# A change to a kernel

A Trainium2 kernel in raw Bass. Each change is traced through the code before it is run; then its result is given, and at the end why.

## The inputs

From the reference program:

~~~python
kernel_name = 'mk_sandwich_d1_jaxref_r4_ac2704'
_drawn_inputs = setup_inputs
def setup_inputs(seed: int=0):
    np.random.seed(seed)
    _w = jnp.asarray
    def _L0_attn_setup():
        import jax, jax.numpy as jnp
        import numpy as np
        DIM = 256
        HEADS = 16
        EPS = 1e-12
        key = jax.random.key(seed)
        ks = jax.random.split(key, 6)
        b, n, dim, h = (2, 512, DIM, HEADS)
        x = jax.random.normal(ks[0], (b, n, dim), dtype=jnp.float32)
        w_qkv = jax.random.normal(ks[1], (3 * dim, dim), dtype=jnp.float32) / np.sqrt(dim)
        w_out = jax.random.normal(ks[2], (dim, dim), dtype=jnp.float32) / np.sqrt(dim)
        b_out = jax.random.normal(ks[3], (dim,), dtype=jnp.float32) * 0.02
        norm_g = jnp.ones((1, h, 1, 1), dtype=jnp.float32)
        norm_b = jnp.zeros((1, h, 1, 1), dtype=jnp.float32)
        return {'x': x, 'w_qkv': w_qkv, 'w_out': w_out, 'b_out': b_out, 'norm_g': norm_g, 'norm_b': norm_b}
    _L0_attn_in = _L0_attn_setup()
    def _L0_ffn_setup():
        import jax, jax.numpy as jnp
        import numpy as np
        B, SEQ, DIM = (2, 1024, 256)
        E, S = (8, 128)
        HID = 4 * DIM
        SCALE = DIM ** 0.5
        def rmsnorm(x, gamma):
            n = jnp.linalg.norm(x, axis=-1, keepdims=True)
            return x / jnp.maximum(n, 1e-12) * SCALE * gamma
        key = jax.random.key(seed)
        ks = jax.random.split(key, 4)
        w_init = lambda k, shape: jax.random.normal(k, shape, dtype=jnp.float32) * 0.02
        return {'x': jax.random.normal(ks[0], (B, SEQ, DIM), dtype=jnp.float32), 'norm_gamma': jnp.ones((DIM,), jnp.float32), 'slot_norm_gamma': jnp.ones((DIM,), jnp.float32), 'slot_embeds': jax.random.normal(ks[1], (E, S, DIM), dtype=jnp.float32), 'w1': w_init(ks[2], (E, DIM, HID)), 'b1': jnp.zeros((E, HID), jnp.float32), 'w2': w_init(ks[3], (E, HID, DIM)), 'b2': jnp.zeros((E, DIM), jnp.float32)}
    _L0_ffn_in = _L0_ffn_setup()
    _d = {'L0_attn_x': _L0_attn_in['x'], 'L0_attn_w_qkv': _L0_attn_in['w_qkv'], 'L0_attn_w_out': _L0_attn_in['w_out'], 'L0_attn_b_out': _L0_attn_in['b_out'], 'L0_attn_norm_g': _L0_attn_in['norm_g'], 'L0_attn_norm_b': _L0_attn_in['norm_b'], 'L0_ffn_norm_gamma': _L0_ffn_in['norm_gamma'], 'L0_ffn_slot_norm_gamma': _L0_ffn_in['slot_norm_gamma'], 'L0_ffn_slot_embeds': _L0_ffn_in['slot_embeds'], 'L0_ffn_w1': _L0_ffn_in['w1'], 'L0_ffn_b1': _L0_ffn_in['b1'], 'L0_ffn_w2': _L0_ffn_in['w2'], 'L0_ffn_b2': _L0_ffn_in['b2']}
    _x0 = _d['L0_attn_x']
    _d['L0_attn_x'] = jax.random.normal(jax.random.fold_in(jax.random.key(seed), 1), (8, 512, 256), dtype=_x0.dtype)
    del _x0
    return _d
def setup_inputs(seed=0):
    import zlib
    import numpy as np
    out = dict(_drawn_inputs(seed))
    spreads = {'L0_attn_norm_g': (1.0, 0.2),
     'L0_attn_norm_b': (0.0, 0.1),
     'L0_ffn_norm_gamma': (1.0, 0.2),
     'L0_ffn_slot_norm_gamma': (1.0, 0.2),
     'L0_ffn_b1': (0.0, 0.1),
     'L0_ffn_b2': (0.0, 0.1)}
    factors = {'L0_attn_b_out': 4.533}
    for name, (base, spread) in spreads.items():
        noise = np.random.default_rng([zlib.crc32(name.encode()), seed]).standard_normal(out[name].shape)
        drawn = base * np.exp(spread * noise) if base else spread * noise
        out[name] = jnp.asarray(drawn.astype(out[name].dtype))
    for name, factor in factors.items():
        out[name] = (out[name] * factor).astype(out[name].dtype)
    return out
~~~

## The kernel

This version passes the check below. Parts that the changes do not touch are left out, as marked.

~~~python
from contextlib import ExitStack
import concourse.bass as bass
from concourse import mybir
from concourse.bass import ds
F32 = mybir.dt.float32
F32R = mybir.dt.float32r
ALU = mybir.AluOpType
ACT = mybir.ActivationFunctionType
AX = mybir.AxisListType
def attention_then_soft_moe(nc, x, wqkv_t, wout_t, bout, norm_g, norm_b, gamma, slot_gamma,
                            slots_in, w1, b1, w2, b2, identity, head_mask, head_pick, out):
    P = 128
    B, N, D = x.shape
    E, _, HID = w1.shape
    S = slots_in.shape[1]
    NT = N // P
    KD = D // P
    KH = HID // P
    HALVES = 2
    EH = E // HALVES
# ... lines 21 to 39 left out
    with ExitStack() as ctx:
# ... lines 41 to 46 left out
        ident = sb("ident", [P, P])
# ... lines 48 to 50 left out
        zero_col = sb("zero_col", [P, 1])
# ... lines 52 to 67 left out
        both = ctx.enter_context(ExitStack())
# ... lines 69 to 81 left out
        with ExitStack() as scope:
# ... lines 83 to 100 left out
            xn = sb("xn", [P, NT, D])
            xn_r = sb("xn_r", [P, 2, NT, D], F32R)
            xnT_r = sb("xnT_r", [P, 2, KD, N], F32R)
# ... lines 104 to 109 left out
            mask = sb("mask", [P, P])
# ... lines 111 to 120 left out
            heads = sb("heads", [P, KD, 2, P])
# ... lines 122 to 127 left out
        with ExitStack() as scope:
            sb = sb_in(scope)
            disp_r = [sb("disp_r0", [P, 2, NT, EH * S], F32R)]
            disp = sb("disp", [P, RING, N])
            y_r = sb("y_r", [P, 2, NT, D], F32R)
            disp_r.append(sb("disp_r1", [P, 2, NT, EH * S], F32R))
# ... lines 134 to 166 left out
        bank = [ctx.enter_context(nc.psum_tensor(f"bank{i}", [P, 512], F32)) for i in range(8)]
# ... lines 168 to 202 left out
        half_normed = sem("half_normed")
        half_hi = sem("half_hi")
        half_split = sem("half_split")
# ... lines 206 to 210 left out
        xn_ready = sem("xn_ready")
        xn_hi = sem("xn_hi")
        xn_split = sem("xn_split")
        xnT_in_psum = sem("xnT_in_psum")
        xnT_hi = sem("xnT_hi")
        xnT_split = sem("xnT_split")
        gram_in_psum = sem("gram_in_psum")
        gram_hi = sem("gram_hi")
        gram_split = sem("gram_split")
# ... lines 220 to 224 left out
        heads_ready = sem("heads_ready")
# ... lines 226 to 304 left out
        N_WARM = 11
        PAIRS = B // 2
        ROUND_AT = [4, 6, 10, 12]
        REST_AT = [5, 7, 12, 14]
        SUM_AT, MEAN_AT, CENTRE_AT = (3, 4), 5, (6, 8)
        BEGUN = 3
        OUT_ROW_AT = [(B - 3, 3), (B - 3, 5), (B - 2, 1), (B - 2, 3), (B - 2, 5), (B - 1, 1), (B - 1, 3), (B - 1, 5)]
        def attention_finished(eng):
            eng.wait_ge(proj_ready, B)
            eng.wait_ge(snT_ready, KD * HALVES)
        def last_front_finished(eng):
            eng.wait_ge(heads_in_psum, B)
# ... lines 317 to 322 stand in the diff
            return disp0[:, m % RING // 2, m % 2, :] if is_batch(b, 0) else disp[:, m % RING, :]
        def dispatch_cols(b, m):
            return [(neg_max0 if is_batch(b, 0) else neg_max)[:, m:m + 1],
                    (z_disp0 if is_batch(b, 0) else z_disp)[:, m:m + 1],
                    (rz_disp0 if is_batch(b, 0) else rz_disp)[:, m:m + 1]]
        def weights_finished(eng):
            eng.wait_ge(slots_ready, B * HALVES * KD)
            eng.wait_ge(comb_exp, B * E)
            for r in range(RING):
                eng.wait_ge(comb_stored[r], 16 * B * E // RING)
        def experts_finished(eng):
            eng.wait_ge(eo_steps, E * HALVES * KH)
# ... lines 335 to 346 left out
        def rest_of_eo(eng, b, u, h):
# ... lines 348 to 351 left out
            es = slice(h * EH, (h + 1) * EH)
            eng.tensor_tensor(eo_r[u][:, 1, es, 0:D], eo_rows(b)[:, es], eo_r[u][:, 0, es, 0:D].bitcast(F32),
                              ALU.subtract).then_inc(eor_split[h], 1)
# ... lines 355 to 358 left out
        def _(sp):
# ... lines 360 to 364 left out
            sp.dma_start(ident[:], identity).then_inc(ident_loaded, 16)
# ... lines 366 to 372 left out
            sp.dma_start(mask[:], head_mask).then_inc(consts_loaded, 16)
# ... lines 374 to 474 left out
        def _(pool):
            for k in range(KD):
                pool.wait_ge(wout_summed, k + 1)
                nc.gpsimd.tensor_scalar(woutT[:, k, :], woutT[:, k, :], w_mean[:, k:k + 1], None, ALU.subtract)\
                    .then_inc(wout_centred, 1)
            pool.wait_ge(bout_summed, 1)
            nc.gpsimd.tensor_scalar(bout_bc[:], bout_bc[:], b_mean[:], None, ALU.subtract).then_inc(bout_centred, 1)
            pool.wait_ge(se_step, 4)
            for h in range(HALVES):
                for n in range(h * EH, (h + 1) * EH):
                    last = nc.gpsimd.tensor_scalar(se[:, n, :], se[:, n, :], se_scale[:, n:n + 1], 1.0,
                                                   ALU.mult, ALU.mult)
                last.then_inc(se_normed, 1)
            def normalise_dispatch(b, m):
                pool.wait_ge(disp_inv, b * E + m + 1)
                alone(pool)
                nc.gpsimd.tensor_scalar(dispatch(b, m), dispatch(b, m), dispatch_cols(b, m)[2], 1.0,
                                        ALU.mult, ALU.mult).then_inc(disp_normed, 1)
            def rest_of_y(b, k):
# ... lines 494 to 496 left out
                nc.gpsimd.tensor_tensor(y_r[:, 1, :, cols], y_of(b)[:, :, cols], y_r[:, 0, :, cols].bitcast(F32),
                                        ALU.subtract).then_inc(y_split, 1)
            def centre_out_rows(j):
                pool.wait_ge(w2_summed, j + 1)
                nc.gpsimd.tensor_scalar(w2_raw[:, j, :], w2_raw[:, j, :], w2_mean[:, j:j + 1], None, ALU.subtract)\
                    .then_inc(w2_centred, 1)
            def weights_of(b, centre=False):
                for m in range(E):
                    if m in (4, 6):
                        rest_of_y(b, m // 2 - 2)
                    normalise_dispatch(b, m)
                    if centre and (b, m) in OUT_ROW_AT:
                        centre_out_rows(OUT_ROW_AT.index((b, m)))
            weights_of(0)
            with pool.Fori(1, B - 3) as b:
                weights_of(b)
            for b in range(B - 3, B):
                weights_of(b, centre=True)
        @block.tensor
# ... lines 516 to 538 stand in the diff
                        if first and m == 0 and n == len(steps) // 2:
                            pe.wait_ge(xn_split, 1)
                        last = pe.matmul(bank[2][:, m * D:(m + 1) * D], xn_r[:, i, t, m * P:(m + 1) * P],
                                         xn_r[:, j, t, :], start=(n == 0), stop=(n == len(steps) - 1))
                last.then_inc(gram_in_psum, 1)
            def gram_times_k(b):
                pe.wait_ge(gram_split, b + 1)
                pe.wait_ge(wqkv_split, 2)
                pe.wait_ge(qT_ready, b * KD + 1)
                steps = [(k, i, j) for k in range(KD) for i, j in PASSES]
                for m in range(KD):
                    for n, (k, i, j) in enumerate(steps):
                        last = pe.matmul(bank[0][:, m * D:(m + 1) * D], gram_r[:, i, k, m * P:(m + 1) * P],
                                         wqkv_r[:, j, k, D:2 * D], start=(n == 0), stop=(n == len(steps) - 1))
                last.then_inc(gk_in_psum, 1)
            def head_products(b):
                pe.wait_ge(gk_split, b + 1)
                steps = [(k, i, j) for k in range(KD) for i, j in PASSES]
# ... lines 557 to 563 stand in the diff
            def value_sums(b):
                for h in range(KD):
                    for k in range(KD):
                        last = pe.matmul(bank[3][:, h:h + 1],
                                         wqkvT[:, k, 2 * D + h * P:2 * D + (h + 1) * P], xsum[:, k:k + 1],
                                         start=(k == 0), stop=(k == KD - 1))
                last.then_inc(sums_in_psum, 1)
            def queries(b):
                pe.wait_ge(xnT_split, b + 1)
                pe.wait_ge(wqkv_split, 1)
                steps = [(k, i, j) for k in range(KD) for i, j in PASSES]
                for h in range(KD):
                    for n, (k, i, j) in enumerate(steps):
                        last = pe.matmul(bank[h][:, :], wqkv_r[:, i, k, h * P:(h + 1) * P], xnT_r[:, j, k, :],
                                         start=(n == 0), stop=(n == len(steps) - 1))
                    last.then_inc(qT_in_psum, 1)
            def gram_times_q(b, first, second):
                pe.wait_ge(heads_ready, b + 1)
                if not first:
                    pe.wait_ge(oT_split, b)
                    pe.wait_ge(snT_ready, KD if second else KD * HALVES)
                for h in range(KD):
# ... lines 586 to 592 stand in the diff
                        at = (t % 2) * D + h * P
                        last = pe.matmul(bank[6 + t // 2][:, at:at + P], qT[:, h, t * P:(t + 1) * P],
                                         heads[:, h, 1, :], start=True, stop=True)
                last.then_inc(o_in_psum, 1)
            def norms(b):
                pe.wait_ge(qGq_ready, b + 1)
                for t in range(NT):
                    for h in range(KD):
                        at = (t * KD + h) * HPT
                        last = pe.matmul(bank[3][:, at:at + HPT], qGq[:, h, t * P:(t + 1) * P], head_sel[:],
                                         start=True, stop=True)
                last.then_inc(norm_in_psum, 1)
            def transpose_o(b):
                pe.wait_ge(o_scaled, b + 1)
                for h in range(KD):
                    for t in range(NT):
                        last = pe.transpose(bank[4 + h][:, t * P:(t + 1) * P], o_tok[:, t, h * P:(h + 1) * P], ident[:])
# ... lines 610 to 620 left out
            def transpose_slots(h):
                pe.wait_ge(se_normed, h + 1)
                pe.wait_ge(oT_split, h + 1)
                for k in range(KD):
                    for e in range(EH):
                        last = pe.transpose(bank[4 + k][:, e * S:(e + 1) * S],
                                            se[:, h * EH + e, k * P:(k + 1) * P], ident[:])
                    last.then_inc(seT_in_psum, 1)
            def attention(b, front=True, back=True, first_back=False, second_back=False, before_y=False):
                if front:
                    transpose_xn(b, not back)
                    gram_of_x(b, not back)
                if back:
                    gram_times_q(b - 1, first_back, second_back)
                    outputs(b - 1, first_back)
                    norms(b - 1)
                if front:
                    queries(b)
                if front:
                    gram_times_k(b)
                if back:
# ... lines 642 to 647 stand in the diff
                if back:
                    projection(b - 1)
            pe.wait_ge(se_step, 1)
            for _ in range(N_WARM):
                pe.matmul(bank[7][:, 0:P], ones_f[:], ones_f[:], start=True, stop=True)
            pe.wait_ge(ident_loaded, 16)
            attention(0, back=False)
            pe.wait_ge(consts_loaded, 16 * N_CONSTS)
            attention(1, first_back=True)
            transpose_slots(0)
            attention(2, second_back=True)
            transpose_slots(1)
            with pe.Fori(3, B - 1) as b:
                attention(b)
            def transpose_y(b, u, first=False, to=6):
# ... lines 663 to 667 left out
                for k in range(KD):
# ... lines 669 to 672 left out
                    for t in range(NT):
                        last = pe.transpose(bank[to + k][:, t * P:(t + 1) * P], y[:, u, t, k * P:(k + 1) * P], ident[:])
# ... lines 675 to 685 left out
            def transpose_dispatch(b, m, first=False):
# ... lines 687 to 689 left out
                for t in range(NT):
                    last = pe.transpose(bank[2 + m % 2][:, t * S:(t + 1) * S], dispatch(b, m)[:, t * P:(t + 1) * P],
                                        ident[:])
                last.then_inc(dispT_in_psum, 1)
            fill_steps = [(t, i, j) for t in range(NT) for i, j in PASSES]
            def fill_slots(b, h, k, part, first=False):
                if part == 0:
                    pe.wait_ge(disp_split, b * E + (h + 1) * EH)
# ... lines 698 to 707 left out
            def transpose_min(b, last=False):
# ... lines 709 to 711 left out
                for t in range(NT):
                    done = pe.transpose(bank[6][:, t * P:(t + 1) * P], run_min[:, t * P:(t + 1) * P], ident[:])
# ... lines 714 to 830 left out
            def combine(b, u, last=False):
# ... lines 832 to 836 left out
                for m, t in order:
                    if t == 0 and m % EH == 0:
                        pe.wait_ge(eor_split[m // EH], b + 1)
# ... lines 840 to 861 left out
        def _(sc):
            act_fn = nc.scalar.activation
            def square_slots(begin, end):
                sc.wait_ge(se_loaded, 16)
                for e in range(begin, end):
                    if e:
                        sc.wait_ge(se_squared, e)
                    act_fn(se_sq[:], se[:, e, :], ACT.Square, bias=zero_col[:], accum_out=se_sum[:, e:e + 1])\
                        .then_inc(se_squared, 1)
            def root_slots():
                sc.wait_ge(se_squared, E)
                act_fn(se_scale[:], se_sum[:], ACT.Sqrt, bias=zero_col[:]).then_inc(se_rooted, 1)
            def round_slots(h):
                for k in range(KD):
                    sc.wait_ge(seT_in_psum, h * KD + k + 1)
                    act_fn(snT[:, 0, k, h * EH * S:(h + 1) * EH * S], bank[4 + k][:, :], ACT.Copy,
                           scale=both_gam[:, k:k + 1]).then_inc(snT_hi, 1)
            def root_first():
                half = NT // 2
                sc.wait_ge(half_aggr, 1)
                act_fn(rstd[:, 0:half], mv[:, 0:half, 1], ACT.Sqrt, bias=eps_ln[:]).then_inc(half_std, 1)
                sc.wait_ge(x_aggr, 1)
                act_fn(rstd[:, half:NT], mv[:, half:NT, 1], ACT.Sqrt, bias=eps_ln[:]).then_inc(x_std, 1)
            def round_first():
                half = NT // 2
                sc.wait_ge(half_normed, 1)
                act_fn(xn_r[:, 0, 0:half], xn[:, 0:half], ACT.Copy).then_inc(half_hi, 1)
                sc.wait_ge(xn_ready, 1)
                act_fn(xn_r[:, 0, half:NT], xn[:, half:NT], ACT.Copy).then_inc(xn_hi, 1)
            def root_x(b):
                sc.wait_ge(x_aggr, b + 1)
                act_fn(rstd[:], mv[:, :, 1], ACT.Sqrt, bias=eps_ln[:]).then_inc(x_std, 1)
            def round_xn(b):
# ... lines 895 to 907 stand in the diff
                if not first:
                    sc.wait_ge(gk_in_psum, b)
                act_fn(gram_r[:, 0], bank[2][:, :].rearrange("p (k d) -> p k d", k=KD), ACT.Copy)\
                    .then_inc(gram_hi, 1)
            def round_gk(b, first):
                if not first:
                    sc.wait_ge(heads_in_psum, b)
                sc.wait_ge(gk_in_psum, b + 1)
                act_fn(gk_r[:, 0], bank[0][:, :].rearrange("p (k d) -> p k d", k=KD), ACT.Copy).then_inc(gk_hi, 1)
            def keep_qT(b, h, first):
                if not first:
                    sc.wait_ge(o_in_psum, b)
                    sc.wait_ge(qGq_ready, b)
                sc.wait_ge(qT_in_psum, b * KD + h + 1)
                act_fn(qT[:, h, :], bank[h][:, :], ACT.Copy).then_inc(qT_ready, 1)
            def root_norm(b):
                sc.wait_ge(norm_clamped, b + 1)
                act_fn(nrm[:], nrm[:], ACT.Sqrt, bias=zero_col[:]).then_inc(norm_rooted, 1)
            def round_oT(b, first):
                if not first:
                    sc.wait_ge(proj_in_psum, b)
                for h in range(KD):
                    sc.wait_ge(oT_in_psum, b * KD + h + 1)
                    alone(sc)
                    act_fn(oT_r[:, 0, h, :], bank[4 + h][:, :], ACT.Identity, bias=vb[:, ds(b % 2, 1), h:h + 1]
                           .rearrange("p a c -> p (a c)")).then_inc(oT_hi, 1)
            def square_proj(b, first=False, begin=0, end=NT):
# ... lines 935 to 938 left out
                for t in range(begin, end):
                    if t:
                        sc.wait_ge(p_squared, b * NT + t)
                    act_fn(squares[:], proj[:, t, :], ACT.Square, bias=zero_col[:], accum_out=proj_sq[:, t:t + 1])\
                        .then_inc(p_squared, 1)
            def root_proj(b, first=False):
# ... lines 945 to 947 left out
                act_fn(rstd2[:], proj_sq[:], ACT.Sqrt, bias=eps_ln[:], scale=1.0 / D).then_inc(p_std, 1)
            def square_x2(b, begin, end):
                for t in range(begin, end):
# ... lines 951 to 958 left out
                    act_fn(squares[:], proj[:, t, :], ACT.Square, scale=-1.0,
                           bias=mv_x[:, ds(at, 1), 0:1].rearrange("p a c -> p (a c)"),
                           accum_out=x2_sq[:, ds(at, 1)]).then_inc(x2_squared, 1)
            def mean_out_weights():
                sc.wait_ge(wout_loaded, 16)
                for k in range(KD):
                    act_fn(w_row[:, k, :], woutT[:, k, :], ACT.Copy, scale=1.0 / D, accum_out=w_mean[:, k:k + 1])\
                        .then_inc(wout_summed, 1)
            def mean_out_bias():
                sc.wait_ge(consts_loaded, 16 * N_CONSTS)
                act_fn(w_row[:, KD, :], bout_bc[:], ACT.Copy, scale=1.0 / D, accum_out=b_mean[:])\
                    .then_inc(bout_summed, 1)
            def attention(b, front=True, following=True, back=True, end=True, first_back=False, first_end=False,
                          before_y=False):
                if before_y:
                    root_x2(0, B // 2)
                if front:
                    round_xnT(b, not back)
                if front and not back:
                    sc.wait_ge(wkv_loaded, 16)
                    act_fn(wqkv_r[:, 0, :, D:3 * D], wqkvT[:, :, D:3 * D], ACT.Copy).then_inc(wqkv_hi, 1)
                if end:
# ... lines 981 to 993 stand in the diff
                    root_norm(b - 1)
                if end and back:
                    square_x2(b - 2, 2, 3)
                if front:
                    keep_qT(b, 0, not back)
                if end and back:
                    square_x2(b - 2, 3, 4)
                if front:
                    keep_qT(b, 1, not back)
                if front and not back:
                    root_x(1)
# ... lines 1005 to 1013 stand in the diff
                    round_yT(0, first=True, at=0)
                if first_back:
                    sc.wait_ge(wout_centred, KD)
                    act_fn(wout_r[:, 0], woutT[:], ACT.Copy).then_inc(wout_hi, 1)
                if following and back:
                    round_xn(b + 1)
            def round_yT(b, first=False, at=6):
                for k in range(KD):
                    sc.wait_ge(yT_in_psum, b * KD + k + 1)
                    if k == 0 and not first:
                        sc.wait_ge(logits_in_psum, b * E)
                    act_fn(yT_r[:, 0, k, :], bank[at + k][:, :], ACT.Copy).then_inc(yT_hi, 1)
            def root_x2(begin, end):
                sc.wait_ge(x2_squared, end * NT)
                cols = slice(begin * NT, end * NT)
                act_fn(roots[:, 0, cols], x2_sq[:, cols], ACT.Sqrt, bias=eps_ln[:], scale=1.0 / D)
                act_fn(roots[:, 1, cols], x2_sq[:, cols], ACT.Sqrt, bias=zero_col[:], scale=1.0 / D)\
                    .then_inc(y_rooted, 1)
            sc.wait_ge(consts_set, 1)
            act_fn(warm[:], zero_col[:], ACT.Sqrt, bias=zero_col[:])
# ... lines 1034 to 1036 left out
            act_fn(wqkv_r[:, 0, :, 0:D], wqkvT[:, :, 0:D], ACT.Copy).then_inc(wqkv_hi, 1)
            attention(0, back=False, end=False)
            attention(1, end=False, first_back=True)
# ... lines 1040 to 1045 left out
            def round_y(b, k, first=False):
# ... lines 1047 to 1053 left out
                act_fn(y_r[:, 0, :, cols], y_of(b)[:, :, cols], ACT.Copy).then_inc(y_hi, 1)
            def exp_dispatch(b, m, first):
# ... lines 1056 to 1059 left out
                act_fn(dispatch(b, m), neg_logits(b, m), ACT.Exp, bias=least, scale=-1.0,
                       accum_out=total).then_inc(disp_exp, 1)
            def round_dispatch(b, m, first):
                sc.wait_ge(dispT_in_psum, b * E + m + 1)
                h = m // EH
                if m % EH == 0 and not first:
# ... lines 1066 to 1068 left out
                elif m == EH:
                    attention_finished(sc)
                act_fn(disp_r[h][:, 0, :, (m % EH) * S:(m % EH + 1) * S],
                       bank[2 + m % 2][:, :].rearrange("p (t s) -> p t s", t=NT), ACT.Copy).then_inc(disp_hi, 1)
            def keep_slots(b, h, k):
                sc.wait_ge(slots_in_psum, (b * HALVES + h) * KD + k + 1)
                alone(sc)
                dst = slots_eo[:, h * EH * HALVES:(h + 1) * EH * HALVES, :].rearrange("p (e f) n -> p e (f n)", f=HALVES)
                at = b * S + b // BH * (KD * HALF - BH * S) + k * HALF
                act_fn(dst[:, :, ds(at, S)], bank[4 + k][:, :].rearrange("p (e s) -> p e s", e=EH), ACT.Copy,
                       scale=gam[:, k:k + 1]).then_inc(slots_ready, 1)
            def exp_combine(b, m):
                sc.wait_ge(comb_shifted, b * E + m + 1)
                act_fn(comb[:, m % RING, :], comb[:, m % RING, :], ACT.Exp, bias=zero_col[:], scale=-1.0)\
                    .then_inc(comb_exp, 1)
            def sum_out_rows(j):
# ... lines 1085 to 1088 left out
                act_fn(w2_row[:], w2_raw[:, j, :], ACT.Copy, scale=1.0 / D, accum_out=w2_mean[:, j:j + 1])\
# ... lines 1090 to 1111 left out
            def weights_of(b, second=False, last=False):
                for m in range(E):
                    if is_batch(b, 2) and m % 2:
                        square_proj(B - 1, begin=m // 2, end=m // 2 + 1)
                    if is_batch(b, 4) and m < NT:
                        square_x2(B - 1, m, m + 1)
                    if is_batch(b, b) and (b, m) in OUT_ROW_AT:
# ... lines 1119 to 1128 left out
                    if is_batch(b, 3) and m == 0:
                        root_proj(B - 1)
                    if is_batch(b, 5) and m == 0:
# ... lines 1132 to 1141 left out
            def round_weights(e, q, n, c):
# ... lines 1143 to 1146 left out
                act_fn(hi, raw, ACT.Copy).then_inc(w_hi[n], 1)
# ... lines 1148 to 1165 left out
            def activate(e, i, first):
# ... lines 1167 to 1173 left out
                act_fn(act[:, i % 2, :], bank[i % RING][:, :], ACT.Gelu, bias=b1_sb[:, ds(e * KH + i % KH, 1)])\
# ... lines 1175 to 1178 left out
                act_fn(act_r[:, i % RING, 0, :], act[:, i % 2, :], ACT.Copy).then_inc(h_hi, 1)
            def round_combine(b, u, m, first=False):
# ... lines 1181 to 1184 left out
                act_fn(comb_r[:, m % RING, 0, :], comb_in[u][:, m, :], ACT.Copy).then_inc(comb_hi, 1)
            def round_eo(b, u, h):
# ... lines 1187 to 1189 left out
                es = slice(h * EH, (h + 1) * EH)
                act_fn(eo_r[u][:, 0, es, 0:D], eo_rows(b)[:, es], ACT.Copy).then_inc(eor_hi, 1)
# ... lines 1192 to 1216 left out
            def square_mix(b, u, t):
                sc.wait_ge(comb_used, (b + 1) * E)
                act_fn(squared[:, t, :], bank[4 * u + t][:, 0:DZ], ACT.Square, bias=zero_col[:],
                       accum_out=mix_sq[:, u, t:t + 1]).then_inc(mix_squared, 1)
            def root_mix(b, u):
# ... lines 1222 to 1224 left out
                act_fn(rstd_d[:, u, :], mix_sq[:, u, :], ACT.Sqrt, bias=zero_col[:], scale=1.0 / D)                    .then_inc(mix_rooted, 1)
# ... lines 1226 to 1248 left out
            for t in range(NT):
                sc.wait_ge(end_mixed, t + 1)
                act_fn(squared[:, t, :], bank[4 + t][:, 0:DZ], ACT.Square, bias=zero_col[:],
                       accum_out=mix_sq[:, 1, t:t + 1]).then_inc(end_squared, 1)
                sc.wait_ge(end_squared, t + 1)
                act_fn(rstd_d[:, 1, t:t + 1], mix_sq[:, 1, t:t + 1], ACT.Sqrt, bias=zero_col[:], scale=1.0 / D)\
                    .then_inc(end_rooted, 1)
        @block.vector
        def _(dve):
            v = nc.vector
            v.memset(eps_ln[:], LN_EPS)
            v.memset(zero_col[:], 0.0)
# ... lines 1261 to 1268 left out
            v.tensor_tensor(pad_r[:, 1], pad[:], pad_r[:, 0].bitcast(F32), ALU.subtract).then_inc(pad_set, 1)
            def scale_slots():
                dve.wait_ge(consts_loaded, 16 * N_CONSTS)
                v.tensor_tensor(both_gam[:], gam[:], sgam[:], ALU.mult).then_inc(se_step, 1)
                dve.wait_ge(se_rooted, 1)
                v.tensor_scalar(se_scale[:], se_scale[:], NORM_EPS, 1.0 / ROOT_D, ALU.max, ALU.mult)\
# ... lines 1275 to 1277 left out
            def rest_of_slots(h):
                for k in range(KD):
                    dve.wait_ge(snT_hi, h * KD + k + 1)
                    cols = slice(h * EH * S, (h + 1) * EH * S)
                    v.scalar_tensor_tensor(out=snT[:, 1, k, cols], in0=bank[4 + k][:, :],
                                           scalar=both_gam[:, k:k + 1], in1=snT[:, 0, k, cols].bitcast(F32),
                                           op0=ALU.mult, op1=ALU.subtract).then_inc(snT_ready, 1)
            def rest_of_wqkv(part):
                cols = slice(D, 3 * D) if part else slice(0, D)
                dve.wait_ge(wqkv_hi, part + 1)
                v.tensor_tensor(wqkv_r[:, 1, :, cols], wqkvT[:, :, cols], wqkv_r[:, 0, :, cols].bitcast(F32),
                                ALU.subtract).then_inc(wqkv_split, 1)
            def norm_first():
                half = NT // 2
                first, second = range(half), range(half, NT)
# ... lines 1293 to 1309 left out
                v.reciprocal(rstd[:, 0:half], rstd[:, 0:half]).then_inc(half_step, 1)
                dve.wait_ge(half_step, 2)
                dve.wait_ge(half_aggr, 1)
                for t in first:
                    last = v.tensor_scalar(xn[:, t, :], xin[:, t, :], mv[:, t, 0:1], rstd[:, t:t + 1],
                                           ALU.subtract, ALU.mult)
                last.then_inc(half_normed, 1)
                dve.wait_ge(x_std, 1)
                v.reciprocal(rstd[:, half:NT], rstd[:, half:NT]).then_inc(x_rstd, 1)
                dve.wait_ge(x_rstd, 1)
                for t in second:
                    last = v.tensor_scalar(xn[:, t, :], xin[:, t, :], mv[:, t, 0:1], rstd[:, t:t + 1],
                                           ALU.subtract, ALU.mult)
                last.then_inc(xn_ready, 1)
                v.tensor_copy(mv_x[:, 0:NT, :], mv[:]).then_inc(x_mean_kept, 1)
                dve.wait_ge(half_hi, 1)
                v.tensor_tensor(xn_r[:, 1, 0:half], xn[:, 0:half], xn_r[:, 0, 0:half].bitcast(F32), ALU.subtract)\
                    .then_inc(half_split, 1)
                dve.wait_ge(xn_hi, 1)
                v.tensor_tensor(xn_r[:, 1, half:NT], xn[:, half:NT], xn_r[:, 0, half:NT].bitcast(F32), ALU.subtract)\
                    .then_inc(xn_split, 1)
# ... lines 1331 to 1336 left out
                alone(dve)
                for t in range(NT):
                    last = v.bn_aggr(mv[:, t, :], st[:, t, :])
                last.then_inc(x_aggr, 1)
            def invert_x_std(b):
                dve.wait_ge(x_std, b + 1)
                v.reciprocal(rstd[:], rstd[:]).then_inc(x_rstd, 1)
            def norm_x(b, begin=0, end=NT):
                if begin == 0:
                    dve.wait_ge(x_rstd, b + 1)
                    dve.wait_ge(xnT_in_psum, b * KD)
                    dve.wait_ge(xn_split, b)
# ... lines 1349 to 1364 stand in the diff
                dve.wait_ge(gram_hi, b + 1)
# ... lines 1366 to 1377 stand in the diff
                                ALU.mult).then_inc(heads_ready, 1)
            def rest_of_gk(b):
                dve.wait_ge(gk_hi, b + 1)
                v.tensor_tensor(gk_r[:, 1], bank[0][:, :].rearrange("p (k d) -> p k d", k=KD),
                                gk_r[:, 0].bitcast(F32), ALU.subtract).then_inc(gk_split, 1)
            def times_q(b):
                dve.wait_ge(gq_in_psum, b + 1)
                for h in range(KD):
                    last = v.tensor_tensor(qGq[:, h, :], bank[4 + h][:, :], qT[:, h, :], ALU.mult)
                last.then_inc(qGq_ready, 1)
            def clamp_norm(b):
                dve.wait_ge(norm_in_psum, b + 1)
                v.tensor_scalar(nrm[:], bank[3][:, 0:NT * KD * HPT], NORM_EPS * NORM_EPS, None, ALU.max)\
                    .then_inc(norm_clamped, 1)
            def scale_o(b):
# ... lines 1393 to 1396 left out
                for c in range(2):
                    last = v.tensor_tensor(
# ... lines 1399 to 1401 left out
                        ALU.mult)
                last.then_inc(o_scaled, 1)
            def rest_of_oT(b):
                for h in range(KD):
                    dve.wait_ge(oT_hi, b * KD + h + 1)
                    alone(dve)
                    last = v.scalar_tensor_tensor(out=oT_r[:, 1, h, :], in0=bank[4 + h][:, :],
                                                  scalar=vb[:, ds(b % 2, 1), h:h + 1].rearrange("p a c -> p (a c)"),
                                                  in1=oT_r[:, 0, h, :].bitcast(F32),
                                                  op0=ALU.add, op1=ALU.subtract)
# ... lines 1412 to 1424 left out
            def add_proj(b, begin=0, end=NT):
# ... lines 1426 to 1430 left out
                for t in range(begin, end):
                    v.scalar_tensor_tensor(out=proj[:, t, :], in0=proj[:, t, :], scalar=rstd2[:, t:t + 1],
                                           in1=x_rows(b, t, 1).rearrange("p a d -> p (a d)"),
                                           op0=ALU.mult, op1=ALU.add).then_inc(x2_ready, 1)
            def rest_of_out_weights():
                dve.wait_ge(wout_hi, 1)
                v.tensor_tensor(wout_r[:, 1], woutT[:], wout_r[:, 0].bitcast(F32), ALU.subtract)\
                    .then_inc(wout_split, 1)
            def attention(b, front=True, following=True, back=True, end=True, first_back=False, first_end=False,
                          before_y=False):
                if end:
# ... lines 1442 to 1444 left out
                if front and not back:
# ... lines 1446 to 1451 left out
                if back:
                    times_q(b - 1)
                if front and back:
                    rest_of_gram(b)
                if end:
                    add_proj(b - 2)
                if back:
                    clamp_norm(b - 1)
                    scale_o(b - 1)
                if first_back:
                    scale_slots()
                if following:
                    invert_x_std(b + 1)
                    norm_x(b + 1, 0, NT if back else NT // 2)
                if before_y:
                    make_y(0, False)
                if front:
                    rest_of_gk(b)
                if front and not back:
                    norm_x(1, NT // 2, NT)
                if back:
                    rest_of_oT(b - 1)
# ... lines 1474 to 1480 stand in the diff
                if before_y:
                    for k in range(KD):
                        rest_of_yT(0, k, at=0)
                if following and back:
                    rest_of_xn(b + 1)
            def scale_y(n, begin, end):
                cols = slice(begin * NT, end * NT)
                inv_dev, length = sc_parts[:, 0, cols], sc_parts[:, 1, cols]
                dve.wait_ge(y_rooted, n + 1)
                v.reciprocal(inv_dev, roots[:, 0, cols]).then_inc(y_step, 1)
                dve.wait_ge(y_step, 4 * n + 1)
                v.scalar_tensor_tensor(out=length, in0=roots[:, 1, cols], scalar=ROOT_D, in1=inv_dev,
                                       op0=ALU.mult, op1=ALU.mult).then_inc(y_step, 1)
                dve.wait_ge(y_step, 4 * n + 2)
                v.tensor_scalar(length, length, NORM_EPS, 1.0 / ROOT_D, ALU.max, ALU.mult).then_inc(y_step, 1)
# ... lines 1496 to 1498 left out
                v.tensor_tensor(sc_y[:, cols], length, inv_dev, ALU.mult).then_inc(y_scaled, 1)
            def make_y(b, free=True):
# ... lines 1501 to 1504 left out
                for t in range(NT):
                    at = b * NT + t
                    last = v.tensor_scalar(y_of(b)[:, t, :], x2[:, t, :], mv_x[:, ds(at, 1), 0:1].rearrange(
                        "p a c -> p (a c)"), sc_y[:, ds(at, 1)], ALU.subtract, ALU.mult)
                last.then_inc(y_ready, 1)
            def rest_of_yT(b, k, at=6):
                dve.wait_ge(yT_hi, b * KD + k + 1)
                v.tensor_tensor(yT_r[:, 1, k, :], bank[at + k][:, :], yT_r[:, 0, k, :].bitcast(F32),
                                ALU.subtract).then_inc(yT_ready, 1)
            norm_first()
            rest_of_wqkv(0)
            attention(0, back=False, end=False)
            attention(1, end=False, first_back=True)
# ... lines 1518 to 1524 left out
            def keep_logits(b, m, first):
# ... lines 1526 to 1530 left out
                v.tensor_scalar(neg_logits(b, m), bank[m % 2][:, :], -1.0, None, ALU.mult, ALU.min,
# ... lines 1532 to 1543 left out
            def shift_combine(b, m, first=False):
# ... lines 1545 to 1548 left out
                v.tensor_tensor(comb[:, m % RING, :], neg_logits(b, m), bank[7][:, :], ALU.subtract)\
# ... lines 1550 to 1554 left out
            def rest_of_dispatch(b, m):
                dve.wait_ge(disp_hi, b * E + m + 1)
                h, cols = m // EH, slice((m % EH) * S, (m % EH + 1) * S)
                v.tensor_tensor(disp_r[h][:, 1, :, cols], bank[2 + m % 2][:, :].rearrange("p (t s) -> p t s", t=NT),
                                disp_r[h][:, 0, :, cols].bitcast(F32), ALU.subtract).then_inc(disp_split, 1)
            def shift_of_tokens(b, first):
# ... lines 1561 to 1566 left out
                for t in range(NT):
                    v.tensor_scalar(diag[:, t, :], ident[:], tok_min[:, t:t + 1], None, ALU.mult)\
# ... lines 1569 to 1608 left out
            def weights_of(b, second=False, last=False):
# ... lines 1610 to 1613 left out
                for m in range(E):
# ... lines 1615 to 1626 left out
                    if is_batch(b, 3) and m >= NT:
                        add_proj(B - 1, m - NT, m - NT + 1)
                    if is_batch(b, 5) and m == 4:
# ... lines 1630 to 1645 left out
            def rest_of_weights(e, q, n, c):
                raw, hi, lo = weight_half(q, n, c)
                dve.wait_ge(w_hi[n], 2 * e + c + 1)
                v.tensor_tensor(lo, raw, hi.bitcast(F32), ALU.subtract).then_inc(w_split[n], 1)
# ... lines 1650 to 1655 left out
            def rest_of_slots(e, f):
                dve.wait_ge(sl_hi, e * HALVES + f + 1)
                v.tensor_tensor(sl_r[f][:, 1], slots_of(e, f), sl_r[f][:, 0].bitcast(F32), ALU.subtract)\
# ... lines 1659 to 1682 left out
            def rest_of_act(e, i):
                n = e * HALVES * KH + i
                dve.wait_ge(h_hi, n + 1)
                v.tensor_tensor(act_r[:, i % RING, 1, :], act[:, i % 2, :], act_r[:, i % RING, 0, :].bitcast(F32),
                                ALU.subtract).then_inc(h_split, 1)
# ... lines 1688 to 1700 left out
            def rest_of_combine(b, u, m):
                dve.wait_ge(comb_hi, b * E + m + 1)
                v.tensor_tensor(comb_r[:, m % RING, 1, :], comb_in[u][:, m, :], comb_r[:, m % RING, 0, :].bitcast(F32),
                                ALU.subtract).then_inc(comb_split, 1)
# ... lines 1705 to 1708 left out
            def mean_of_rows(e):
                dve.wait_ge(w2_summed, 3 * e + KH - 1)
                v.tensor_scalar(w2_mean[:], w2_mean[:], 1.0 / D, None, ALU.mult).then_inc(w2_summed, 1)
            def centre_rows(e, c):
                dve.wait_ge(w2_summed, 3 * e + KH)
                cols = slice(c * KH // 2, (c + 1) * KH // 2)
                v.tensor_tensor(w2_raw[:, cols, :], w2_raw[:, cols, :], w2_mean[:, cols].unsqueeze(2)
                                .to_broadcast([P, KH // 2, D]), ALU.subtract).then_inc(w2_centred, 1)
            def centre_bias(c, step):
                es = slice(c * EH, (c + 1) * EH)
# ... lines 1719 to 1721 left out
                else:
                    dve.wait_ge(b2_summed, 3)
                    v.tensor_tensor(b2_bc[:, es], b2_bc[:, es], b2_mean[:, es].unsqueeze(2).to_broadcast([P, EH, D]),
                                    ALU.subtract).then_inc(b2_centred, 1)
            def centre(e, i, first):
# ... lines 1727 to 1735 left out
                if i == MEAN_AT:
                    mean_of_rows(e)
                    if first:
                        dve.wait_ge(b2_summed, 2)
                        v.tensor_scalar(b2_mean[:], b2_mean[:], 1.0 / D, None, ALU.mult).then_inc(b2_summed, 1)
# ... lines 1741 to 1774 left out
            def mix_with_x2(b, u):
# ... lines 1776 to 1782 left out
                for t in range(NT):
                    last = v.scalar_tensor_tensor(out=mix[:, u, t, :], in0=bank[4 * u + t][:, 0:D],
                                                  scalar=rstd_d[:, u, t:t + 1], in1=x2_d[:, u, t, :],
                                                  op0=ALU.mult, op1=ALU.add)
# ... lines 1787 to 1804 left out
            for t in range(NT):
# ... lines 1806 to 1808 left out
                v.scalar_tensor_tensor(out=mix[:, 1, t, :], in0=bank[4 + t][:, 0:D], scalar=rstd_d[:, 1, t:t + 1],
                                       in1=x2_d[:, 1, t, :], op0=ALU.mult, op1=ALU.add).then_inc(end_ready, 1)
def kernel(L0_attn_x, L0_attn_w_qkv, L0_attn_w_out, L0_attn_b_out, L0_attn_norm_g, L0_attn_norm_b,
# ... lines 1812 to 1816 left out
    P = 128
    x = np.asarray(L0_attn_x)
    D = x.shape[2]
    heads = np.asarray(L0_attn_norm_g).size
    per_head = D // heads
# ... lines 1822 to 1849 left out
~~~

## The check

Each version is built for the chip and then run in the instruction-level simulator with its race detector on. The run must end, and the outputs must be finite and agree with the reference within bounds. A version can fail by a data race, a semaphore race, a deadlock, NaN or inf, wrong values, a read of memory that it has not written, or a refusal by the build. The simulator fills memory that was never written with NaN and refuses most reads of bytes that still belong to an earlier tile.

## Change 1, to the kernel above

~~~diff
--- before.py
+++ after.py
@@ -317,6 +317,10 @@
             eng.wait_ge(xn_split, B)
         def is_batch(b, n):
             return isinstance(b, int) and b == n
+        def xnT_bank(b, k):
+            return bank[6 + k] if is_batch(b, 1) else bank[k]
+        def heads_bank(b):
+            return bank[4] if is_batch(b, 0) else bank[2]
         def neg_logits(b, m):
             return neg_lt0[:, m // 2, m % 2, :] if is_batch(b, 0) else neg_lt[:, m, :]
         def dispatch(b, m):
@@ -516,23 +520,29 @@
         def _(pe):
             def transpose_xn(b, first):
                 if first:
-                    pe.wait_ge(half_normed, 1)
-                    for k in range(KD):
-                        for t in range(NT // 2):
-                            pe.transpose(bank[k][:, t * P:(t + 1) * P], xn[:, t, k * P:(k + 1) * P], ident[:])
+                    half_of_xn(0)
                 pe.wait_ge(xn_ready, b + 1)
-                if not first:
+                if not first and not is_batch(b, 1):
                     pe.wait_ge(gk_split, b)
                 for k in range(KD):
-                    for t in range(NT // 2 if first else 0, NT):
-                        last = pe.transpose(bank[k][:, t * P:(t + 1) * P], xn[:, t, k * P:(k + 1) * P], ident[:])
+                    for t in range(NT // 2 if first or is_batch(b, 1) else 0, NT):
+                        last = pe.transpose(xnT_bank(b, k)[:, t * P:(t + 1) * P], xn[:, t, k * P:(k + 1) * P], ident[:])
                     last.then_inc(xnT_in_psum, 1)
+            def half_of_xn(b):
+                pe.wait_ge(half_normed, b + 1)
+                for k in range(KD):
+                    for t in range(NT // 2):
+                        pe.transpose(xnT_bank(b, k)[:, t * P:(t + 1) * P], xn[:, t, k * P:(k + 1) * P], ident[:])
             def gram_of_x(b, first):
                 if first:
                     pe.wait_ge(half_split, 1)
                 else:
                     pe.wait_ge(xn_split, b + 1)
-                    pe.wait_ge(heads_ready, b)
+                    if is_batch(b, 1):
+                        pe.wait_ge(half_split, 2)
+                        pe.wait_ge(gram_split, 1)
+                    else:
+                        pe.wait_ge(heads_ready, b)
                 steps = [(t, i, j) for t in range(NT) for i, j in PASSES]
                 for m in range(KD):
                     for n, (t, i, j) in enumerate(steps):
@@ -557,7 +567,7 @@
                 for h in range(KD):
                     for n, (k, i, j) in enumerate(steps):
                         both = wqkv_r[:, j, k, D:3 * D].rearrange("p (a c) -> p a c", a=2)[:, :, h * P:(h + 1) * P]
-                        last = pe.matmul(bank[2][:, h * D:(h + 1) * D].rearrange("p (a c) -> p a c", a=2),
+                        last = pe.matmul(heads_bank(b)[:, h * D:(h + 1) * D].rearrange("p (a c) -> p a c", a=2),
                                          gk_r[:, i, k, h * P:(h + 1) * P], both,
                                          start=(n == 0), stop=(n == len(steps) - 1))
                 last.then_inc(heads_in_psum, 1)
@@ -586,7 +596,9 @@
                     last = pe.matmul(bank[4 + h][:, :], heads[:, h, 0, :], qT[:, h, :], start=True, stop=True)
                 last.then_inc(gq_in_psum, 1)
             def outputs(b, first):
-                if not first:
+                if first:
+                    pe.wait_ge(xnT_split, 2)
+                else:
                     pe.wait_ge(proj_ready, b)
                 for t in range(NT):
                     for h in range(KD):
@@ -642,6 +654,8 @@
                     transpose_o(b - 1)
                 if front:
                     value_sums(b)
+                    if not back:
+                        half_of_xn(1)
                     head_products(b)
                 if before_y:
                     transpose_y(0, 0, first=True, to=0)
@@ -895,13 +909,20 @@
                 sc.wait_ge(xn_ready, b + 1)
                 sc.wait_ge(gram_in_psum, b)
                 act_fn(xn_r[:, 0], xn[:], ACT.Copy).then_inc(xn_hi, 1)
+            def round_second():
+                half = NT // 2
+                sc.wait_ge(half_normed, 2)
+                sc.wait_ge(gram_in_psum, 1)
+                act_fn(xn_r[:, 0, 0:half], xn[:, 0:half], ACT.Copy).then_inc(half_hi, 1)
+                sc.wait_ge(xn_ready, 2)
+                act_fn(xn_r[:, 0, half:NT], xn[:, half:NT], ACT.Copy).then_inc(xn_hi, 1)
             def round_xnT(b, first):
                 if not first:
                     sc.wait_ge(qT_in_psum, b * KD)
                     sc.wait_ge(sums_in_psum, b)
                 for k in range(KD):
                     sc.wait_ge(xnT_in_psum, b * KD + k + 1)
-                    act_fn(xnT_r[:, 0, k, :], bank[k][:, :], ACT.Identity, bias=zero_col[:],
+                    act_fn(xnT_r[:, 0, k, :], xnT_bank(b, k)[:, :], ACT.Identity, bias=zero_col[:],
                            accum_out=xsum[:, k:k + 1]).then_inc(xnT_hi, 1)
             def round_gram(b, first):
                 sc.wait_ge(gram_in_psum, b + 1)
@@ -981,13 +1002,16 @@
                     square_proj(b - 2, first_end)
                     root_proj(b - 2, first_end)
                 if first_back:
-                    square_slots(EH, E)
-                    root_slots()
-                    mean_out_bias()
+                    mean_out_weights()
+                    square_slots(0, EH)
                 if front:
                     round_gram(b, not back)
                 if following and back:
                     root_x(b + 1)
+                if first_back:
+                    square_slots(EH, E)
+                    root_slots()
+                    mean_out_bias()
                 if end and back:
                     square_x2(b - 2, 0, 2)
                 if back:
@@ -1005,9 +1029,7 @@
                 if front:
                     round_gk(b, not back)
                 if front and not back:
-                    round_xn(1)
-                    mean_out_weights()
-                    square_slots(0, EH)
+                    round_second()
                 if back:
                     round_oT(b - 1, first_back)
                 if before_y:
@@ -1349,16 +1371,26 @@
                 for t in range(begin, end):
                     last = v.tensor_scalar(xn[:, t:t + 1, :], x_rows(b, t, 1), mv[:, t, 0:1], rstd[:, t:t + 1],
                                            ALU.subtract, ALU.mult)
-                if end == NT:
+                if end < NT:
+                    last.then_inc(half_normed, 1)
+                else:
                     last.then_inc(xn_ready, 1)
                     v.tensor_copy(mv_x[:, ds(b * NT, NT), :], mv[:]).then_inc(x_mean_kept, 1)
+            def rest_of_second():
+                half = NT // 2
+                dve.wait_ge(half_hi, 2)
+                v.tensor_tensor(xn_r[:, 1, 0:half], xn[:, 0:half], xn_r[:, 0, 0:half].bitcast(F32), ALU.subtract)\
+                    .then_inc(half_split, 1)
+                dve.wait_ge(xn_hi, 2)
+                v.tensor_tensor(xn_r[:, 1, half:NT], xn[:, half:NT], xn_r[:, 0, half:NT].bitcast(F32), ALU.subtract)\
+                    .then_inc(xn_split, 1)
             def rest_of_xn(b):
                 dve.wait_ge(xn_hi, b + 1)
                 v.tensor_tensor(xn_r[:, 1], xn[:], xn_r[:, 0].bitcast(F32), ALU.subtract).then_inc(xn_split, 1)
             def rest_of_xnT(b):
                 for k in range(KD):
                     dve.wait_ge(xnT_hi, b * KD + k + 1)
-                    last = v.tensor_tensor(xnT_r[:, 1, k, :], bank[k][:, :], xnT_r[:, 0, k, :].bitcast(F32),
+                    last = v.tensor_tensor(xnT_r[:, 1, k, :], xnT_bank(b, k)[:, :], xnT_r[:, 0, k, :].bitcast(F32),
                                            ALU.subtract)
                 last.then_inc(xnT_split, 1)
             def rest_of_gram(b):
@@ -1366,12 +1398,13 @@
                 v.tensor_tensor(gram_r[:, 1], bank[2][:, :].rearrange("p (k d) -> p k d", k=KD),
                                 gram_r[:, 0].bitcast(F32), ALU.subtract).then_inc(gram_split, 1)
             def keep_heads(b, first):
+                heads_psum = heads_bank(b)
                 dve.wait_ge(heads_in_psum, b + 1)
                 if not first:
                     dve.wait_ge(o_in_psum, b)
                 for h in range(KD):
-                    v.tensor_tensor(heads[:, h, 0, :], bank[2][:, h * D:h * D + P], mask[:], ALU.mult)
-                    v.scalar_tensor_tensor(out=heads[:, h, 1, :], in0=bank[2][:, h * D + P:(h + 1) * D],
+                    v.tensor_tensor(heads[:, h, 0, :], heads_psum[:, h * D:h * D + P], mask[:], ALU.mult)
+                    v.scalar_tensor_tensor(out=heads[:, h, 1, :], in0=heads_psum[:, h * D + P:(h + 1) * D],
                                            scalar=g_col[:, h:h + 1], in1=mask[:], op0=ALU.mult, op1=ALU.mult)
                 dve.wait_ge(sums_in_psum, b + 1)
                 v.tensor_tensor(vb[:, ds(b % 2, 1), :].rearrange("p a c -> p (a c)"), bank[3][:, 0:KD], b_col[:],
@@ -1474,7 +1507,7 @@
                 if first_back:
                     rest_of_out_weights()
                 if front and not back:
-                    rest_of_xn(1)
+                    rest_of_second()
                     dve.wait_ge(consts_loaded, 16 * N_CONSTS)
                 if front:
                     keep_heads(b, not back)
~~~

### Trace

1. The diff in order.
   - Helpers: `xnT_bank(b, k)` gives banks 6 and 7 for batch 1, else 0 and 1. `heads_bank(b)` gives bank 4 for batch 0, else 2.
   - PE `transpose_xn`: batch 1 drops the `gk_split` wait and transposes only t=2,3. New `half_of_xn(b)` waits `half_normed` b+1.
   - PE `gram_of_x(1)`: `heads_ready` 1 becomes `half_split` 2 and `gram_split` 1.
   - PE `head_products`: bank from `heads_bank`. `outputs(0)` gains `xnT_split` 2. `half_of_xn(1)` goes between `value_sums(0)` and `head_products(0)`.
   - ACT: `round_second` replaces `round_xn(1)`; `round_xnT` reads `xnT_bank`; `mean_out_weights` and `square_slots(0, EH)` move into attention(1); the other slot work moves past `root_x(2)`.
   - DVE: `norm_x` increments `half_normed` when `end < NT`; `rest_of_second` replaces `rest_of_xn(1)`; `rest_of_xnT` and `keep_heads` use the new banks.

2. Does `half_normed` reach 2 exactly once? `norm_first` gives 1. `norm_x(b + 1, 0, NT if back else NT // 2)` has end 2 only in attention(0), giving 2. The call `norm_x(1, 2, 4)` and the calls with `back` take the else branch, so `xn_ready` goes to 2 and then by one per batch. Counts agree.

3. Can a wait for the first value be met by a later increment? `half_normed` 2 needs `xnT_in_psum` 2 and `xn_split` 1, so PE and ACT have already passed their first waits. `half_hi` 2 comes after `gram_in_psum` 1 on ACT, and `half_split` 2 follows `half_hi` 2, hence after PE's wait for `half_split` 1. Each semaphore has one incrementing engine. No confusion.

4. Is xn half 0 rewritten too early? `norm_x(1, 0, 2)` waits `xnT_in_psum` 2 (all eight batch-0 transposes issued and completed in order) and `xn_split` 1, which implies ACT's `xn_hi` 1 and both earlier roundings. The second call writes t=2,3 while PE's `half_of_xn(1)` and ACT read only t=0,1: disjoint bytes. For batch 2 the waits are `xnT_in_psum` 4 and `xn_split` 2. PE matmul-class instructions complete in program order by the Trainium skill's TensorE page, so 4 covers `half_of_xn(1)`; 2 covers `round_second`. Ordered.

5. xn_r for batch 1: `round_second` waits `gram_in_psum` 1 before writing plane 0. `rest_of_second` waits `half_hi` 2 and `xn_hi` 2, so its plane 1 writes also follow that gram. These waits equally order the DVE reads of xn after its own writes, through `half_normed` 2 and `xn_ready` 2. PE reads after `xn_split` 2 and `half_split` 2. Batch 2's `round_xn` waits `gram_in_psum` 2, which follows both splits. Nothing open.

6. Banks 6 and 7: which accesses can meet? Before attention(1) only the warm matmuls touch bank 7, on PE. `half_of_xn(1)` writes columns 0 to 255 of both; `transpose_xn(1)` writes 256 to 511 after `xn_ready` 2. ACT reads bank 6 after `xnT_in_psum` 3 and bank 7 after 4; DVE reads after `xnT_hi` 3 and 4. The next writer is `outputs(0)`, at `bank[6 + t // 2]`, behind `pe.wait_ge(xnT_split, 2)`, which follows both readers. All 512 columns are written before the reads, so no NaN enters. Closed by that new wait.

7. Banks 4 and 5: `head_products(0)` writes bank 4, two runs of 256 columns, exactly one bank. `keep_heads(0)` reads it after `heads_in_psum` 1. The next writer, `gram_times_q(0)`, waits `heads_ready` 1, incremented after the reads in DVE order. Bank 5 has no earlier user. Fine.

8. Bank 2: gram(0) is read by ACT (`gram_hi` 1) and DVE (`gram_split` 1). `gram_of_x(1)` waits `gram_split` 1, which follows both. Is the dropped `heads_ready` 1 missed? Heads of batch 0 are in bank 4, so no. `head_products(1)` writes bank 2 after `gram_times_k(1)` waited `gram_split` 2. `gram_of_x(2)` still waits `heads_ready` 2. gram_r is guarded by `gk_in_psum` 1 in `round_gram`.

9. Banks 0 and 1: the dropped wait was `gk_split` 1. `queries(1)` writes both banks. PE already passed `pe.wait_ge(gk_split, b + 1)` in `head_products(0)`. That value follows DVE's read of bank 0 and ACT's `round_gk(0)`, itself after `keep_qT(0, 1)` in ACT's strict FIFO. Banks 0 and 1 are free. `transpose_xn(2)` has its wait for 2.

10. Bank 3: `norms(0)` comes after `heads_ready` 1, waited for in `gram_times_q(0)`, so the read of sums for vb is done. xsum is rewritten after `sums_in_psum` 1. Unaltered.

11. Does attention(0) deadlock? PE: `gram_times_k(0)`, sums, `half_of_xn(1)` needing `half_normed` 2, then `head_products(0)`. DVE: invert, `norm_x(1, 0, 2)`, `rest_of_gk(0)`, `norm_x(1, 2, 4)`, `rest_of_second`, `keep_heads(0)`. ACT: `keep_qT`, `root_x(1)`, `round_gk(0)`, `round_second`. `norm_x(1, 0, 2)` needs only `x_std` 2 and finished batch-0 work. `gk_hi` needs `gk_in_psum`, issued before PE's new wait. No cycle.

12. Does attention(1) deadlock? `outputs(0)` needs `rest_of_xnT(1)`. Its call is in left-out DVE lines; the printed part from `times_q` to the end of attention has no such call, so it lies before `times_q`, and needs only ACT's `round_xnT(1)`, first in ACT's attention(1). `round_gram(1)` needs `gram_in_psum` 2, which precedes PE's back part. `root_x(2)` needs `x_aggr` 3 and now stands before `root_slots`, on which DVE's `scale_slots` waits. The statistics call is likewise absent from the printed span after `times_q`, so it too comes before `scale_slots`. `se_rooted` therefore arrives.

13. Moved slot and weight work: `mean_out_weights` precedes ACT's `wait_ge(wout_centred, KD)` in the same attention. Pool consumes `wout_summed`, `bout_summed`, then `se_step` 4 in its order, all produced before `transpose_slots(0)` needs `se_normed` 1. `square_slots(0, EH)` runs before `(EH, E)`, so its `se_squared` waits count up 1 to 7 and `root_slots` gets 8. Pool rewrites se only after `se_step` 4, past `se_rooted`. No buffer grows.

14. Forecast: no fault found. The riskiest new access is `outputs(0)` overwriting banks 6 and 7 after batch 1's transposes, closed by `pe.wait_ge(xnT_split, 2)`. The residue of doubt is the left-out DVE lines before `times_q`. The version should pass.

Verdict before the run: it passes the check (chance of passing: 93 in 100).

### Result

The version passed the check.

## Why change 1 passed

A near version failed with a data race:

~~~text
PsumBankConflict: PSUM bank conflict (core 0): PE WRITE(bank6) and the earlier Activation READ(bank6) both use PSUM bank 6, partitions 0-31, and nothing orders them: the earlier instruction is Activation instruction #17 and engine PE is only synchronized with Activation instructions through #16.
Prior Instruction I-4855 : ACT Activation wait:S[xnT_in_psum]>=3 out=[dt.float32r@xnT_r_set:[[2048, 128], [1, 512]], dt.float32@xsum_set:[[2, 128], [1, 1]]] in=[dt.float32@bank6_set:[[512, 128], [1, 512]], dt.float32@zero_col_set:[[1, 128], [1, 1]], 1, 0] func=ActivationFunctionType.Identity  update:S[xnT_hi]++1
[cut]
~~~

From that version to this one:

~~~diff
--- before.py
+++ after.py
@@ -597,5 +597,7 @@
                 last.then_inc(gq_in_psum, 1)
             def outputs(b, first):
-                if not first:
+                if first:
+                    pe.wait_ge(xnT_split, 2)
+                else:
                     pe.wait_ge(proj_ready, b)
                 for t in range(NT):
~~~

The change parks batch 1's x transpose in banks 6 and 7 (`bank[6 + k] if is_batch(b, 1)`). In the same `attention(1, first_back=True)`, PE then runs `outputs(0)`, which writes `bank[6 + t // 2]`, so banks 6 and 7 again. Between the transposes and that write, `round_xnT(1)` on Activation and `rest_of_xnT(1)` on Vector must read both banks.

No other wait on PE's path covers these reads. `gram_split` 1, `heads_ready` 1 and `half_split` 2 all concern earlier work, and `proj_ready` is not waited for at b=0. The new `pe.wait_ge(xnT_split, 2)` does cover them: Vector increments it after its last read, and each of those reads waited on `xnT_hi`, so on Activation's reads, up to 4.

The near version differs only in this wait. Its message names exactly the pair: a PE write of bank 6 and the Activation Identity read waiting `S[xnT_in_psum]>=3`, with PE synchronized through Activation #16 and the read being #17. The rule that two engines need an order on a PSUM bank and partition quadrant is in the message, and the Trainium skill's PSUM page gives the same rule for the chip.

The other moves hold by printed waits: `gram_of_x(1)` waits `gram_split` 1 for bank 2, and batch 0's heads sit in bank 4 until `heads_ready` 1. Behaviour on the chip: not run.

The trace in hindsight. Step 6 decided it: the writes of `outputs(0)` to banks 6 and 7 are closed by `xnT_split` 2, and the near version's message confirms that this line carries the order. One phrase there is false: "Before attention(1) only the warm matmuls touch bank 7". `half_of_xn(1)` is called inside `attention(0)` and writes columns 0 to 255 of bank 7 too; it is on PE, so nothing changes.

Step 12 rested on left-out Vector lines for the places of `rest_of_xnT(1)` and the batch-2 statistics. It inferred them from the printed span after `times_q`. The pass settles that no deadlock arises in the simulator. The remaining counts recount correctly: eight batch-0 transposes, `half_normed` 2, `xnT_in_psum` 4, `se_squared` 8.

To carry over. When a change moves a PSUM result to banks that another routine on PE writes soon afterwards, list every engine that still reads the moved result and find the wait before that writer's first trip, above all where its usual wait is skipped by a `first` flag.
